# A change to a kernel

A Trainium2 kernel in Tile for eight cores. Each change is traced through the code before it is run; then its result is given, and at the end why.

## The reference

~~~python
import numpy as np
import jax
import jax.numpy as jnp
def _softmax(x, axis=-1):
    return jax.nn.softmax(x, axis=axis)
def _gelu(x):
    return jax.nn.gelu(x, approximate=True)
def _silu(x):
    return jax.nn.silu(x)
def _sigmoid(x):
    return jax.nn.sigmoid(x)
def _layernorm(x, axis=-1, eps=1e-5):
    m = jnp.mean(x, axis=axis, keepdims=True)
    v = jnp.var(x, axis=axis, keepdims=True)
    return (x - m) / jnp.sqrt(v + eps)
def _scatter_add(tgt, idx, src, axis=0):
    return tgt.at[idx].add(src)
def _segment_sum(src, seg, n):
    return jax.ops.segment_sum(src, seg, n)
kernel_name = 'mk_rec_standalone_d1_rec_0c4865'
def setup_float32(seed: int = 0):
    np.random.seed(seed)
    _w = jnp.asarray
    def _rec_inputs():
        import jax
        import jax.numpy as jnp
        _rk = jax.random.key(0)
        r_inputs = -0.000292821 + 1.00034 * jax.random.normal(jax.random.fold_in(_rk, 1), (4096, 32, 64), jnp.float32)
        return r_inputs
    r_inputs = _rec_inputs()
    def _L0_rec_setup():
        import jax, jax.numpy as jnp
        import numpy as np
        F = 32
        def _pair_indices(f):
            i_idx, j_idx = np.triu_indices(f, k=1)
            return (jnp.asarray(i_idx), jnp.asarray(j_idx))
        key = jax.random.key(0)
        k1, k2 = jax.random.split(key)
        B, D = (2048, 64)
        P = F * (F - 1) // 2
        inputs = jax.random.normal(k1, (B, F, D), dtype=jnp.float32)
        W = jax.random.normal(k2, (P, D, D), dtype=jnp.float32) * (1.0 / np.sqrt(D))
        return {'inputs': inputs, 'W': W}
    _L0_rec_all = _L0_rec_setup()
    _L0_rec_in = {k: v for k, v in _L0_rec_all.items() if k in ('W', )}
    del _L0_rec_all
    return {
        "r_inputs": r_inputs,
        "L0_rec_W": _L0_rec_in["W"],
    }
def reference_float32(r_inputs, L0_rec_W):
    import jax
    import jax.numpy as jnp
    def _L0_rec_ref(inputs, W):
        import jax, jax.numpy as jnp
        import numpy as np
        F = 32
        def _pair_indices(f):
            i_idx, j_idx = np.triu_indices(f, k=1)
            return (jnp.asarray(i_idx), jnp.asarray(j_idx))
        i_idx, j_idx = _pair_indices(F)
        vi = inputs[:, i_idx, :]
        vj = inputs[:, j_idx, :]
        vdotw = jnp.einsum('bpd,pde->bpe', vi, W)
        inter = vdotw * vj
        B = inputs.shape[0]
        return inter.reshape(B, -1)
    y = _L0_rec_ref(r_inputs, L0_rec_W)
    return y
def setup_inputs():
    return {k: jnp.asarray(v).astype(jnp.bfloat16) for k, v in setup_float32(0).items()}
def reference(**inputs):
    out = reference_float32(**{k: v.astype(jnp.float32) for k, v in inputs.items()})
    return jax.tree.map(lambda v: v.astype(jnp.bfloat16), out)
~~~

## The kernel

This version passes the check below.

~~~python
from concourse import bass, mybir, masks
from concourse.libnrt import ArmIdentity
from concourse.kernels.custom_comms.operand import get_peer_info
GROUPS = [list(range(8))]
F, D, B = 32, 64, 4096
NT = 4
P_PAIRS = F * (F - 1) // 2
NCH = 16
CU = P_PAIRS // NCH
CC = CU * D
HP = 16
CUTS = [0, 4, 8, 12, 18, 24, CU]
OWN = [0, 4, 8, 12, 18, 24, CU]
LOADS = [("x", 0, 5), ("w", 0, 12), ("x", 5, 17), ("w", 12, 24),
         ("x", 17, 25), ("x", 25, F)]
HELPER = 1
FIRST = [(1,), (2, 3), (4, 5), (6, 7)]
X_ROUND = {9: 1, 19: 2, 35: 3}
def input_shard_spec():
    return {}
def off(i):
    return i * (2 * F - i - 1) // 2
def segments(p0, p1):
    res = []
    for i in range(F - 1):
        a, b = max(p0, off(i)), min(p1, off(i + 1))
        if a < b:
            res.append((i, a - off(i), b - off(i)))
    return res
def halves(p0, p1):
    for i, j0, j1 in segments(p0, p1):
        mid = (CU if p1 - p0 < HP else p0 // CU * CU + HP) - off(i)
        for a, b in ((j0, min(j1, mid)), (max(j0, mid), j1)):
            if a < b:
                yield i, a, b
def kernel(tc, ins, outs):
    nc = tc.nc
    bf = mybir.dt.bfloat16
    f32 = mybir.dt.float32
    POOL = mybir.EngineType.Pool
    x, w, out = ins["r_inputs"], ins["L0_rec_W"], outs[0]
    xf = x.rearrange("b f d -> b (f d)")
    phys = {a.logical: a.pa for a in (ArmIdentity(k, n=128) for k in range(128))}
    with (
        tc.tile_pool(name="const", bufs=1) as cpool,
        tc.tile_pool(name="xt", bufs=2) as xtpool,
        tc.tile_pool(name="stg", bufs=5) as spool,
        tc.tile_pool(name="ps", bufs=4, space=bass.MemoryType.PSUM) as ppool,
    ):
        ident = cpool.tile([128, 128], bf, name="ident")
        W = [cpool.tile([128, (HP if c else CU) * D], bf, name=f"W{c}") for c in range(NCH)]
        xts = [cpool.tile([128, F * D], bf, name=f"x{t}") for t in range(NT)]
        xh = cpool.tile([128, F * D], bf, name="xh")
        slots = cpool.tile([128, 7, 2, CC], bf, name="slots")
        shared = [slots[:]] + [W[c][:] for c in range(1, NCH)] + [xts[t][:] for t in range(1, NT)]
        def w_at(c, p):
            p -= c * CU
            return (0, p * D) if c == 0 or p < HP else (D, (p - CU + HP) * D)
        def load_w(c, p0, p1, cond=None, eng=nc.scalar):
            if c > 0 and p0 == c * CU + HP:
                h, b, p0 = D, 0, p1 - HP
            else:
                h, b = w_at(c, p0)
            kw = {} if cond is None else {"cond": cond}
            return eng.dma_start(
                out=W[c][h:h + D, b:b + (p1 - p0) * D].rearrange("d (p e) -> d p e", e=D),
                in_=w[p0:p1].rearrange("p d e -> d p e"), **kw)
        nc.vector.memset(ident[:], 1.0)
        made = nc.gpsimd.affine_select(out=ident[:], in_=ident[:], pattern=[[-1, 128]], base=0, channel_multiplier=1,
                                compare_op=mybir.AluOpType.is_equal, fill=0.0)
        with tc.collective(replica_groups=GROUPS, shared_outs=shared, sems=31) as cc:
            arr = [[None] + list(cc.sems[0:7]), [None] + list(cc.sems[7:14])]
            credit, first = cc.sems[14:16], cc.sems[16:20]
            w_sem, x_sem = cc.sems[20:24], [None] + list(cc.sems[24:27])
            second = x_sem[1:3]
            local_near, local_far, local_credit, local_aux = cc.sems[27:31]
            def after(load, inst):
                tc.add_manual_dep(load.ins, inst.ins.name, mybir.DependencyInfo(
                    mybir.DependencyClass.Sync, mybir.DependencyReason.DATA), reason="order")
            for arm in tc.SwitchCoreId([mybir.EngineType.SP], n=128):
                row = (arm.logical % 8) * NT * 128
                for kind, a, b in LOADS:
                    if kind == "w":
                        load_w(0, a, b, eng=nc.sync)
                    else:
                        nc.sync.dma_start(out=xts[0][:, a * D:b * D], in_=xf[row:row + 128, a * D:b * D])
            pid_a = nc.scalar.partition_id()
            after(load_w(0, 24, CU, eng=nc.gpsimd), made)
            def transposes(t, xT, i0, i1, copy):
                res = None
                for g in range(i0, i1, 8):
                    n = min(8, i1 - g)
                    pt = ppool.tile([128, 1024], bf, name="pt", tag="ps")
                    for q in range(n):
                        i = g + q
                        nc.tensor.transpose(pt[:, q * 128:(q + 1) * 128],
                                            xts[t][:, i * D:(i + 2) * D], ident[:])
                    res = copy(xT[:, g * 128:(g + n) * 128], pt[:, 0:n * 128])
                return res
            def compute(t, c, p0, p1, xT, stg):
                last = None
                for i, j0, j1 in halves(p0, p1):
                    h, b = w_at(c, off(i) + j0)
                    m = i if h == 0 else i - 1
                    n = (j1 - j0) * D
                    ps = ppool.tile([128, HP * D], f32, name="ps", tag="ps")
                    for s in range(0, n, 512):
                        e = min(n, s + 512)
                        nc.tensor.matmul(ps[:, s:e], lhsT=xT[h:h + D, m * 128:(m + 1) * 128],
                                         rhs=W[c][h:h + D, b + s:b + e], start=True, stop=True)
                    o = (off(i) + j0 - c * CU) * D
                    xo = (i + 1 + j0) * D
                    last = nc.vector.tensor_mul(stg[:, o:o + n], ps[:, 0:n], xts[t][:, xo:xo + n])
                return last
            pending = [[] for _ in range(8)]
            def send(r, peer, dst, src, sem, aux=False):
                n = peer.peer_dma_mask.bit_count()
                local = local_aux if aux else local_near if n == 16 else local_far
                settle(r, local)
                cc.remote_dma(dst, src, remote_sem=sem, pid=peer.peer_pid, routing_id=peer.peer_routing_id,
                              dma_engine_mask=peer.peer_dma_mask, local_sem=local)
                pending[r].append((local, n, src))
            def settle(r, local=None):
                for p in list(pending[r]):
                    if local is None or p[0] is local:
                        cc.wait_inc(p[0], p[1], block_collective=True,
                                    acquire_for_writing=[] if p[2] is None else [p[2]])
                        pending[r].remove(p)
            def core_arms():
                before = [list(p) for p in pending]
                for arm in tc.SwitchCoreId([POOL], n=128):
                    r = arm.logical % 8
                    pending[r] = list(before[r])
                    chip = arm.logical - r
                    peers = [get_peer_info(arm.pa, phys[chip + q]) for q in range(8)]
                    back = [get_peer_info(phys[chip + q], arm.pa).peer_dma_mask.bit_count() for q in range(8)]
                    yield r, peers, back
            def exchange(k, stg, a, b, r, peers, back):
                if r == 0:
                    for q in range(1, 8):
                        cc.wait_inc(arr[k % 2][q], back[q], acquire=[slots[:, q - 1, k % 2, a:b]])
                else:
                    send(r, peers[0], slots[:, r - 1, k % 2, a:b], stg[:, a:b], arr[k % 2][r])
            def first_exchange(stg, a, b, r, peers, back):
                if r == 0:
                    for s, qs in enumerate(FIRST):
                        cc.wait_inc(first[s], sum(back[q] for q in qs), acquire=[slots[:, q - 1, 0, a:b] for q in qs])
                else:
                    s = [r in qs for qs in FIRST].index(True)
                    send(r, peers[0], slots[:, r - 1, 0, a:b], stg[:, a:b], first[s])
            def aux_w(c, r, peers, back, h0=0, h1=128, sem=None):
                a = W[c][h0:h1, :]
                sem = w_sem[c % 4] if sem is None else sem
                if r == 0:
                    cc.wait_inc(sem, back[HELPER], acquire=[a])
                elif r == HELPER:
                    send(r, peers[0], a, a, sem, True)
            def aux_x(t, r, peers, back):
                if r == 0:
                    cc.wait_inc(x_sem[t], back[HELPER], acquire=[xts[t][:]])
                elif r == HELPER:
                    send(r, peers[0], xts[t][:], xh[:], x_sem[t], True)
                    settle(r, local_aux)
            rows = out.rearrange("(r t p) c -> p r t c", r=8, p=128)
            def store(q0, q1, t, k, a, b, step=1, eng=nc.sync, p=None):
                c = k % NCH * CC
                src = stgs[k][:, a:b] if q0 == 0 else slots[:, q0 - 1:q1 - 1:step, k % 2, a:b]
                dst = rows[:, 0, t, c + a:c + b] if q0 == 0 else rows[:, q0:q1:step, t, c + a:c + b]
                eng.dma_start(out=dst, in_=src, cond=((pid if p is None else p) == 0))
            stgs = {}
            lasts = {}
            def load_x(dst, src, cond):
                return [nc.scalar.dma_start(out=dst[:].rearrange("p (f g d) -> p g f d", g=2, d=D)[:, g],
                                            in_=src.rearrange("p (f g d) -> p g f d", g=2, d=D)[:, g], cond=cond)
                        for g in range(2)]
            def fetch(k):
                loads = []
                if k < NCH:
                    loads.append(load_w(k, k * CU, k * CU + HP, cond=(pid_a != 0)))
                    loads.append(load_w(k, k * CU + HP, (k + 1) * CU, cond=(pid_a != 0)))
                if k + 2 in X_ROUND:
                    t = X_ROUND[k + 2]
                    loads += load_x(xts[t], xf[bass.ds(pid_a * (NT * 128) + t * 128, 128), :], pid_a != 0)
                if k + 1 in X_ROUND:
                    t = X_ROUND[k + 1]
                    loads += load_x(xh, xf[t * 128:(t + 1) * 128, :], pid_a == HELPER)
                if loads and k - 2 in lasts:
                    after(loads[0], lasts[k - 2])
            xT = xtpool.tile([128, (F - 1) * 128], bf, name="xT")
            A, M, E = 4 * D, 12 * D, CC
            MID = (1, 2, 3)
            stgs[0] = spool.tile([128, CC], bf, name="stg")
            stgs[1] = spool.tile([128, CC], bf, name="stg")
            def pool_store(q0, q1, a, b, step=1):
                nc.gpsimd.dma_start(out=rows[:, q0:q1:step, 0, a:b], in_=slots[:, q0 - 1:q1 - 1:step, 0, a:b])
            transposes(0, xT, 0, 1, nc.vector.tensor_copy)
            first_mul = compute(0, 0, CUTS[0], CUTS[1], xT, stgs[0])
            after(load_w(1, CU, CU + HP, cond=(pid_a != 0)), first_mul)
            for r, peers, back in core_arms():
                first_exchange(stgs[0], 0, A, r, peers, back)
                if r == 0:
                    pool_store(1, 2, 0, A)
                    pool_store(2, 4, 0, A)
            compute(0, 0, CUTS[1], CUTS[2], xT, stgs[0])
            half = compute(0, 0, CUTS[2], CUTS[3], xT, stgs[0])
            after(load_w(1, CU + HP, 2 * CU, cond=(pid_a != 0)), half)
            for r, peers, back in core_arms():
                if r == 0:
                    for s, qs in enumerate((MID[:1], MID[1:])):
                        cc.wait_inc(second[s], sum(back[q] for q in qs), acquire=[slots[:, q - 1, 0, A:M] for q in qs])
                    pool_store(1, 2, A, M)
                    pool_store(2, 4, A, M)
                elif r in MID:
                    send(r, peers[0], slots[:, r - 1, 0, A:M], stgs[0][:, A:M], second[r > 1], True)
            for a, b in zip(CUTS[3:], CUTS[4:]):
                lasts[0] = compute(0, 0, a, b, xT, stgs[0])
            transposes(0, xT, 1, 2, nc.vector.tensor_copy)
            for r, peers, back in core_arms():
                if r == 0:
                    for q in range(1, 8):
                        cc.wait_inc(arr[0][q], back[q], acquire=[slots[:, q - 1, 0, (M if q in MID else A):E]])
                else:
                    a = M if r in MID else A
                    send(r, peers[0], slots[:, r - 1, 0, a:E], stgs[0][:, a:E], arr[0][r])
            for arm in tc.SwitchCoreId([mybir.EngineType.SP, mybir.EngineType.Activation], n=128):
                if arm.logical % 8 == 0:
                    for q in (4, 6):
                        nc.scalar.dma_start(out=rows[:, q:q + 2, 0, 0:A], in_=slots[:, q - 1:q + 1, 0, 0:A])
                    for a, b in zip(OWN, OWN[1:]):
                        nc.sync.dma_start(out=rows[:, 0, 0, a * D:b * D], in_=stgs[0][:, a * D:b * D])
                    for q, a in ((1, M), (4, A)):
                        nc.sync.dma_start(out=rows[:, q, 0, a:E], in_=slots[:, q - 1, 0, a:E])
            for r, peers, back in core_arms():
                aux_w(1, r, peers, back, 0, D)
            compute(0, 1, CU, CU + HP // 2, xT, stgs[1])
            lasts[0] = compute(0, 1, CU + HP // 2, CU + HP, xT, stgs[1])
            fetch(2)
            H = HP * D
            for r, peers, back in core_arms():
                aux_w(1, r, peers, back, D, 128, x_sem[3])
                if r == 0:
                    cc.wait_inc(w_sem[0], back[1], acquire=[slots[:, 0, 1, 0:H]])
                elif r == 1:
                    send(r, peers[0], slots[:, 0, 1, 0:H], stgs[1][:, 0:H], w_sem[0])
            lasts[1] = compute(0, 1, CU + HP, 2 * CU, xT, stgs[1])
            for r, peers, back in core_arms():
                if r == 0:
                    for q in range(1, 8):
                        cc.wait_inc(arr[1][q], back[q], acquire=[slots[:, q - 1, 1, (H if q == 1 else 0):E]])
                else:
                    a = H if r == 1 else 0
                    send(r, peers[0], slots[:, r - 1, 1, a:E], stgs[1][:, a:E], arr[1][r])
                aux_w(2, r, peers, back)
            transposes(0, xT, 2, F - 1, nc.scalar.copy)
            pid = nc.sync.partition_id()
            store(0, 1, 0, 1, 0, H)
            store(1, 2, 0, 1, 0, H)
            store(5, 6, 0, 0, A, E)
            store(0, 1, 0, 1, H, E)
            store(6, 7, 0, 0, A, E)
            store(2, 3, 0, 0, M, E)
            store(1, 2, 0, 1, H, E)
            store(3, 4, 0, 0, M, E)
            store(7, 8, 0, 0, A, E)
            for q in (4, 5, 2, 6, 3, 7):
                store(q, q + 1, 0, 1, 0, E)
            for k in range(2, NT * NCH):
                t, c = divmod(k, NCH)
                if c == 0:
                    xT = xtpool.tile([128, (F - 1) * 128], bf, name="xT")
                    transposes(t, xT, 0, F - 1, nc.scalar.copy)
                stgs[k] = spool.tile([128, CC], bf, name="stg")
                fetch(k + 1)
                lasts[k] = compute(t, c, c * CU, (c + 1) * CU, xT, stgs[k])
                for r, peers, back in core_arms():
                    if r == 0:
                        settle(0, local_credit)
                        for q in range(1, 8):
                            m = peers[q].peer_dma_mask
                            cc.remote_sem_update(credit[k % 2], pid=peers[q].peer_pid, routing_id=peers[q].peer_routing_id,
                                                 dma_engine_mask=m & -m, release=[slots[:, q - 1, k % 2, :]], local_sem=local_credit)
                        pending[0].append((local_credit, 7, None))
                    else:
                        cc.wait_inc(credit[k % 2], 1, block_collective=True)
                    exchange(k, stgs[k], 0, E, r, peers, back)
                    if k + 1 < NCH:
                        aux_w(k + 1, r, peers, back)
                    if k in X_ROUND:
                        aux_x(X_ROUND[k], r, peers, back)
                for q in range(8):
                    store(q, q + 1, t, k, 0, E)
            for r, peers, back in core_arms():
                settle(r)
~~~

## The check

Each version is built for the chip and then run in the instruction-level simulator with its race detector on. The run must end, and the outputs must be finite and agree with the reference within bounds. A version can fail by a data race, a semaphore race, a deadlock, NaN or inf, wrong values, a read of memory that it has not written, or a refusal by the build. The simulator fills memory that was never written with NaN and refuses most reads of bytes that still belong to an earlier tile. Tile gives a tile its slot at its first write; tiles of one tag take their slots in the order in which the code first writes them, while other ready work may be reordered; a deadlock over slots is found when the kernel is built.

## Change 1, to the kernel above

~~~diff
--- before.py
+++ after.py
@@ -5,6 +5,7 @@
 F, D, B = 32, 64, 4096
 NT = 4
 P_PAIRS = F * (F - 1) // 2
+NS = 3
 NCH = 16
 CU = P_PAIRS // NCH
 CC = CU * D
@@ -51,7 +52,7 @@
         W = [cpool.tile([128, (HP if c else CU) * D], bf, name=f"W{c}") for c in range(NCH)]
         xts = [cpool.tile([128, F * D], bf, name=f"x{t}") for t in range(NT)]
         xh = cpool.tile([128, F * D], bf, name="xh")
-        slots = cpool.tile([128, 7, 2, CC], bf, name="slots")
+        slots = cpool.tile([128, 7, NS, CC], bf, name="slots")
         shared = [slots[:]] + [W[c][:] for c in range(1, NCH)] + [xts[t][:] for t in range(1, NT)]
         def w_at(c, p):
             p -= c * CU
@@ -68,12 +69,12 @@
         nc.vector.memset(ident[:], 1.0)
         made = nc.gpsimd.affine_select(out=ident[:], in_=ident[:], pattern=[[-1, 128]], base=0, channel_multiplier=1,
                                 compare_op=mybir.AluOpType.is_equal, fill=0.0)
-        with tc.collective(replica_groups=GROUPS, shared_outs=shared, sems=31) as cc:
-            arr = [[None] + list(cc.sems[0:7]), [None] + list(cc.sems[7:14])]
-            credit, first = cc.sems[14:16], cc.sems[16:20]
-            w_sem, x_sem = cc.sems[20:24], [None] + list(cc.sems[24:27])
+        with tc.collective(replica_groups=GROUPS, shared_outs=shared, sems=39) as cc:
+            arr = [[None] + list(cc.sems[7 * i:7 * i + 7]) for i in range(NS)]
+            credit, first = cc.sems[21:24], cc.sems[24:28]
+            w_sem, x_sem = cc.sems[28:32], [None] + list(cc.sems[32:35])
             second = x_sem[1:3]
-            local_near, local_far, local_credit, local_aux = cc.sems[27:31]
+            local_near, local_far, local_credit, local_aux = cc.sems[35:39]
             def after(load, inst):
                 tc.add_manual_dep(load.ins, inst.ins.name, mybir.DependencyInfo(
                     mybir.DependencyClass.Sync, mybir.DependencyReason.DATA), reason="order")
@@ -138,9 +139,9 @@
             def exchange(k, stg, a, b, r, peers, back):
                 if r == 0:
                     for q in range(1, 8):
-                        cc.wait_inc(arr[k % 2][q], back[q], acquire=[slots[:, q - 1, k % 2, a:b]])
-                else:
-                    send(r, peers[0], slots[:, r - 1, k % 2, a:b], stg[:, a:b], arr[k % 2][r])
+                        cc.wait_inc(arr[k % NS][q], back[q], acquire=[slots[:, q - 1, k % NS, a:b]])
+                else:
+                    send(r, peers[0], slots[:, r - 1, k % NS, a:b], stg[:, a:b], arr[k % NS][r])
             def first_exchange(stg, a, b, r, peers, back):
                 if r == 0:
                     for s, qs in enumerate(FIRST):
@@ -164,7 +165,7 @@
             rows = out.rearrange("(r t p) c -> p r t c", r=8, p=128)
             def store(q0, q1, t, k, a, b, step=1, eng=nc.sync, p=None):
                 c = k % NCH * CC
-                src = stgs[k][:, a:b] if q0 == 0 else slots[:, q0 - 1:q1 - 1:step, k % 2, a:b]
+                src = stgs[k][:, a:b] if q0 == 0 else slots[:, q0 - 1:q1 - 1:step, k % NS, a:b]
                 dst = rows[:, 0, t, c + a:c + b] if q0 == 0 else rows[:, q0:q1:step, t, c + a:c + b]
                 eng.dma_start(out=dst, in_=src, cond=((pid if p is None else p) == 0))
             stgs = {}
@@ -265,6 +266,7 @@
             for q in (4, 5, 2, 6, 3, 7):
                 store(q, q + 1, 0, 1, 0, E)
             for k in range(2, NT * NCH):
+                bound = k >= NS
                 t, c = divmod(k, NCH)
                 if c == 0:
                     xT = xtpool.tile([128, (F - 1) * 128], bf, name="xT")
@@ -273,15 +275,15 @@
                 fetch(k + 1)
                 lasts[k] = compute(t, c, c * CU, (c + 1) * CU, xT, stgs[k])
                 for r, peers, back in core_arms():
-                    if r == 0:
+                    if r == 0 and bound:
                         settle(0, local_credit)
                         for q in range(1, 8):
                             m = peers[q].peer_dma_mask
-                            cc.remote_sem_update(credit[k % 2], pid=peers[q].peer_pid, routing_id=peers[q].peer_routing_id,
-                                                 dma_engine_mask=m & -m, release=[slots[:, q - 1, k % 2, :]], local_sem=local_credit)
+                            cc.remote_sem_update(credit[k % NS], pid=peers[q].peer_pid, routing_id=peers[q].peer_routing_id,
+                                                 dma_engine_mask=m & -m, release=[slots[:, q - 1, k % NS, :]], local_sem=local_credit)
                         pending[0].append((local_credit, 7, None))
-                    else:
-                        cc.wait_inc(credit[k % 2], 1, block_collective=True)
+                    elif bound:
+                        cc.wait_inc(credit[k % NS], 1, block_collective=True)
                     exchange(k, stgs[k], 0, E, r, peers, back)
                     if k + 1 < NCH:
                         aux_w(k + 1, r, peers, back)
~~~

### Trace

1. The diff, in order.
 - `NS = 3`: a new constant.
 - `slots` goes from `[128, 7, 2, CC]` to `[128, 7, NS, CC]`, SBUF, shared.
 - `sems=31` becomes 39. `arr` becomes three lists, `credit` three semaphores, and `first`, `w_sem`, `x_sem` and the local ones are renumbered.
 - `exchange` and `store` index slots and `arr` by `k % NS`.
 - `bound = k >= NS` gates the credit send and the credit wait, both now indexed by `k % NS`.

2. Space. `CU = 496 // 16 = 31` and `CC = 31 * 64 = 1984`. Bytes per partition:
 - slots 7·3·1984·2 = 83328 (was 55552)
 - W 3968 + 15·2048 = 34688
 - xts 16384, xh 4096, ident 256
 - xT 2·7936 = 15872
 - stg 5·3968 = 19840

 The sum is 174464. The Trainium skill's SBUF page gives about 208 KiB usable (212992), so roughly 38 KB stays free. PSUM is not touched.

3. Semaphore carving.
 - `cc.sems[7 * i:7 * i + 7]` for i = 0, 1, 2 covers 0..20.
 - `credit` takes 21..23, `first` 24..27, `w_sem` 28..31, `x_sem[1..3]` 32..34, the locals 35..38.

 That is 39 in all, with no overlap and no gap. `FIRST` has four groups for four `first` semaphores. `second = x_sem[1:3]` is still `x_sem[1]` and `x_sem[2]`. The change takes eight more of the 256 on the core, of which some are reserved.

4. Is an old `k % 2` left somewhere that must agree with `k % 3`? The prologue uses literals: `slots[:, r - 1, 0, ...]` with `arr[0]` for chunk 0, and `slots[:, r - 1, 1, ...]` with `arr[1]` for chunk 1. Both agree with 0 % 3 and 1 % 3. `store(5, 6, 0, 0, A, E)` reads index 0 and `store(1, 2, 0, 1, 0, H)` index 1. `pool_store` and the scalar DMA read index 0. In the loop, `exchange`, `store`, the release and the credit all use `k % NS`. Writer and reader name the same slot for each k.

5. First trip without credit, k = 2. Peers send into slot 2 under `arr[2][r]` and wait for nothing from core 0. Could core 0 still be using those bytes? No printed line touches index 2 before k = 2: chunks 0 and 1 write and read indices 0 and 1 only. Chunks 0 and 1 also send into fresh slots with no credit, resting on `shared_outs=shared`, which lists `slots[:]` whole, so index 2 has the same entry condition. Core 0 reads only after `cc.wait_inc(arr[2][q], back[q], acquire=[slots[:, q - 1, 2, 0:E]])`, and the stores of k = 2 follow that acquire.

6. Second use of each slot.
 - k = 3: `bound` is true. Core 0 issues `remote_sem_update(credit[0], ..., release=[slots[:, q - 1, 0, :]])`. The release covers the whole row, so it stands behind every reader of index 0: the `pool_store`s, the scalar DMA, and the sync stores of chunk 0. Peers wait on `credit[0]` for 1 and then write slot 0.
 - k = 4 does the same with slot 1, behind the chunk 1 stores.
 - k = 5 releases slot 2 behind the stores of k = 2.
 - A middle trip, k = 30: slot 0, last used by k = 27, released on `credit[0]`.
 - The last, k = 63: slot 0, last used at k = 60.

 Writes therefore never meet pending reads.

7. Does each wait meet only its own increment? `arr[0][q]` counts chunk 0, then k = 3. The k = 3 increment comes after the peer's credit wait. Core 0 sends that credit from Pool after its chunk 0 `wait_inc` on `arr[0]`. For `arr[2][q]`, k = 5 likewise follows a credit sent after the k = 2 wait. `credit[0]` is incremented at k = 3 and at k = 6. Before k = 6 core 0 has passed `exchange(3)`, whose data each peer sent only after consuming the k = 3 credit. Increment and wait counts match: k = 3..63 on both arms, one each, and no credit stays unread at the end.

8. Did the removed k = 2 credit also order a semaphore of another kind? `w_sem[c % 4]` is the candidate, since the helper now runs k = 2 unheld.
 - At k = 2 `aux_w(3)` uses `w_sem[3]`, which is fresh.
 - At k = 3 `aux_w(4)` uses `w_sem[0]`, used earlier by core 1's H send. Core 0 waits on that in the prologue, before its k = 3 credit, and the helper sends after that credit.
 - At k = 4 `w_sem[1]` was used by the first half of `aux_w(1)`, waited long before.
 - At k = 5 `w_sem[2]` was used by `aux_w(2)` in the prologue.

 In `x_sem`, index 1 is reused at k = 9, 2 at k = 19 and 3 at k = 35. All lie after many credits issued behind core 0's earlier waits. This suspicion closes on the k = 3 credit.

9. Local semaphores. `settle(0, local_credit)` at k = 3 finds nothing pending; at k = 4 it waits for the 7 recorded at k = 3. The append stays inside the bound branch, so no wait without increments appears at k = 2. `send` settles `local_near`, `local_far` and `local_aux` as before. The final `settle(r)` clears the last 7.

10. Deadlock. At trip k core 0's Pool first needs the stores of k - 3, which sit on SP behind the acquire of k - 3, already passed in Pool order. Peers need that credit only. Neither side waits for something later in the other's order. `stg` has 5 buffers; from k = 6 on the send of k - 5 is settled by the send of k - 4, which precedes the compute of k without needing it. Going from two slots to three only loosens this.

11. Operands. The per-peer step in slots becomes 3·1984 = 5952 elements, along a later dimension within one partition's row of 41664, so no partition is stepped by a later dimension. Each slot starts at a multiple of 3968 bytes, aligned for bf16. `bound` is a Python boolean, so both arms trace normally, and at k = 2 the block still holds the exchange.

12. Weighing. The riskiest new access is the uncredited remote write into slot index 2 at k = 2. It closes because no earlier line uses index 2, and the next write there, at k = 5, waits for `credit[2]` behind `release=[slots[:, q - 1, 2, :]]`. The second risk, reuse of `w_sem[0]` by a helper running ahead, closes on the k = 3 credit. Space and semaphore numbering add up. What remains is any unseen builder limit on collective semaphores, which the printed lines do not show. The forecast is a pass.

Verdict before the run: it passes the check (chance of passing: 90 in 100).

### Result

The version failed with a semaphore race.

~~~text
concourse.bass_interp.WorkerRaceCondition: Worker process crashed during simulation: 1 (exit code 1)
Worker 1 raised bass_rust.SemaphoreRace: core 1 (I-2808) increments semaphore 129:collective_28_88 from 16 to 32 and is ordered neither after SP (I-127260)'s wait for it >= 16 nor after core 1 (I-1818) (incremented it to 16), which that wait counted: on hardware it may land first and be what that wait saw instead.
~~~

## Trying a fix

`collective_28` fits `cc.sems[28]`, which is `w_sem[0]`. Core 1's I-1818 (0 to 16) is its `0:H` send of chunk 1; I-2808 (16 to 32) is `aux_w(4)` at k = 3. SP's wait I-127260 for 16 belongs to `store(1, 2, 0, 1, 0, H)`, since `wait_inc` itself holds nothing. Before the change, the k = 3 credit released slot 1, behind that store. With `k % NS` it releases core 1's slot 0, whose readers all precede that store. Step 8's closure therefore fails. The repair must separate the two counts: a fresh semaphore for the `0:H` send does so without an extra release. Later reuse holds: `aux_w(k + 1)` follows W[k - 3]'s wait, through SP's own-row store and the k - 3 release.

~~~diff
--- before.py
+++ after.py
@@ -70,5 +70,5 @@
         made = nc.gpsimd.affine_select(out=ident[:], in_=ident[:], pattern=[[-1, 128]], base=0, channel_multiplier=1,
                                 compare_op=mybir.AluOpType.is_equal, fill=0.0)
-        with tc.collective(replica_groups=GROUPS, shared_outs=shared, sems=39) as cc:
+        with tc.collective(replica_groups=GROUPS, shared_outs=shared, sems=40) as cc:
             arr = [[None] + list(cc.sems[7 * i:7 * i + 7]) for i in range(NS)]
             credit, first = cc.sems[21:24], cc.sems[24:28]
@@ -76,4 +76,5 @@
             second = x_sem[1:3]
             local_near, local_far, local_credit, local_aux = cc.sems[35:39]
+            head = cc.sems[39]
             def after(load, inst):
                 tc.add_manual_dep(load.ins, inst.ins.name, mybir.DependencyInfo(
@@ -241,7 +242,7 @@
                 aux_w(1, r, peers, back, D, 128, x_sem[3])
                 if r == 0:
-                    cc.wait_inc(w_sem[0], back[1], acquire=[slots[:, 0, 1, 0:H]])
+                    cc.wait_inc(head, back[1], acquire=[slots[:, 0, 1, 0:H]])
                 elif r == 1:
-                    send(r, peers[0], slots[:, 0, 1, 0:H], stgs[1][:, 0:H], w_sem[0])
+                    send(r, peers[0], slots[:, 0, 1, 0:H], stgs[1][:, 0:H], head)
             lasts[1] = compute(0, 1, CU + HP, 2 * CU, xT, stgs[1])
             for r, peers, back in core_arms():
~~~

`head` gains one count in the whole kernel, so no later increment can stand in for it, and `w_sem[0]` first serves `aux_w(4)`. Its next use, `aux_w(8)` at k = 7, follows the release of chunk 4, hence the wait for W[4]. Data slots keep their per-slot releases. The count rises to 40 with indices 0 to 39, and space stays the same. A builder limit on semaphores or another hidden reuse race remains possible, but neither appears in the printed lines. Chance of passing: 87 in 100.

The patched version passed the check.

The check reported no race and no second fault in the patched version, which was not run on a chip. The patch cures the reuse: the `0:H` send has its own count in `head`, and `w_sem[0]` is left to the W sends. It adds no wait and keeps all three slots and the uncredited k = 2 trip; it gives up only one more semaphore. The try's "must separate the two counts" is too strong: ordering core 1's `aux_w(4)` behind the store that waits for the `0:H` send would also be a repair.

## Why change 1 failed

The deciding rule comes from the tools' settled facts: a `wait_inc` on one of `cc.sems` without `block_collective=True` itself holds nothing; this core's later users of the buffers in `acquire=` wait for the count. The message supplies the race rule.

Before the change, the k = 3 credit protected these lines: for core 1 its `release=` named index 1, whose readers include the store that waits for the H send.

The message's "may land first" was not run on a chip.

The trace in hindsight. Step 8 went wrong. It picked the right pair and closed it with "Core 0 waits on that in the prologue, before its k = 3 credit". That assumed the plain `wait_inc` holds Pool. Only the waits in `settle` and the peers' credit wait carry `block_collective=True`; this one has only `acquire=[slots[:, 0, 1, 0:H]]`.

The check was to ask which bytes the k = 3 credit releases. Step 6 had written the index 0 release down, and step 12 still rested on "the k = 3 credit".

The same assumption makes the reason in step 7 ("after its chunk 0 `wait_inc`") and step 10 ("already passed in Pool order") false. For `arr[0]` the release behind the slot's readers gives the order instead. Step 7's "has passed `exchange(3)`" and "after the k = 2 wait", and step 8's `x_sem` credits "issued behind core 0's earlier waits", rest on it too, though no fault was reported there.

Step 8's "waited long before" for `w_sem[1]`, and its like for `w_sem[2]`, prove nothing either. There the order comes from SP's store of core 0's own row, which waits for the compute that read W, and from the release behind the next store. The space sum in step 2 and the 39 semaphores in step 3 recount correctly.

To carry over. When a change renumbers ring slots, list every semaphore reused under another buffer's credit, and check that the new increment is still ordered after the earlier wait or after the increments it counted. A credit gives that order when its `release=` names bytes whose readers made that wait or are ordered after it; a `wait_inc` on one of `cc.sems` without `block_collective=True` itself holds nothing, and this core's later users of the buffers in its `acquire=` wait for the count.
